# A change to a kernel

A Trainium2 kernel in raw Bass. Each change is traced through the code before it is run; then its result is given, and at the end why.

## The inputs

From the reference program:

~~~python
kernel_name = 'mk_sandwich_d2_jaxref_r8_7b5e5b'
~~~

The reference program's inputs, by name, type and shape:

~~~text
L0_attn_x: float32 [8, 256, 128]
L0_attn_w_qkv: float32 [384, 128]
L0_attn_w_out: float32 [128, 128]
L0_attn_b_out: float32 [128]
L0_attn_norm_g: float32 [1, 16, 1, 1]
L0_attn_norm_b: float32 [1, 16, 1, 1]
L0_ffn_Wqkv: float32 [6, 128, 3072]
L0_ffn_q_scale: float32 [6, 64]
L0_ffn_k_scale: float32 [6, 64]
L0_ffn_Wo: float32 [6, 1024, 128]
L0_ffn_ln_g: float32 [6, 128]
L0_ffn_ln_b: float32 [6, 128]
L0_ffn_W1: float32 [6, 128, 682]
L0_ffn_b1: float32 [6, 682]
L0_ffn_W2: float32 [6, 341, 128]
L0_ffn_b2: float32 [6, 128]
L1_attn_Wq: float32 [128, 128]
L1_attn_Wk: float32 [128, 128]
L1_attn_Wv: float32 [128, 128]
L1_attn_Wo: float32 [128, 128]
L1_attn_rel_emb: float32 [32, 16]
L1_ffn_gate_w: float32 [128, 8]
L1_ffn_gate_b: float32 [8]
L1_ffn_w1: float32 [8, 128, 512]
L1_ffn_b1: float32 [8, 512]
L1_ffn_w2: float32 [8, 512, 128]
L1_ffn_b2: float32 [8, 128]
~~~

## The kernel

This version passes the check below. Parts that the changes do not touch are left out, as marked.

~~~python
from contextlib import ExitStack
import concourse.bass as bass
from concourse import mybir
from concourse.alu_op_type import AluOpType as ALU
ACT = mybir.ActivationFunctionType
F32 = mybir.dt.float32
BF16 = mybir.dt.bfloat16
AX = mybir.AxisListType.X
P = 128
B, S, DIM, H = 8, 256, 128, 16
TOK = B * S
DEPTH = 6
ITEMS = DEPTH * B
DH = 64
PAIRS = H // 2
WIN = 32
NW = S // WIN
FF = int(DIM * 4 * 2 / 3)
FFR = FF - 2 * P
HD = DIM // H
NE, EF = 8, 512
# ... lines 22 to 28 stand in the diff
    COL[_name] = (NCONST, NCONST + _width)
    NCONST += _width
EARLY = COL["rot"][0]
LN_S1 = 0
LN_S2 = LN_S1 + 3 * (B // 2)
# ... lines 34 to 37 left out
def unit_b(j):
    return LN_S1 + (3 * j + 2 if j < B // 2 - 1 else 3 * j + 1)
# ... lines 40 to 48 stand in the diff
        eng.wait_ge(s, value)
def build(nc, a, out):
    ctx = ExitStack()
    with ctx:
        def sb(name, shape, dt=F32):
            return ctx.enter_context(nc.sbuf_tensor(name, shape, dt))
        def sem(name):
            return ctx.enter_context(nc.semaphore(name))
        bank = [ctx.enter_context(nc.psum_tensor(f"bank{i}", [P, 512], F32)) for i in range(5)]
        obank = ctx.enter_context(nc.psum_tensor("obank", [P, 2, 512], F32))
        lnbank = ctx.enter_context(nc.psum_tensor("lnbank", [P, 512], F32))
        vbank = lnbank
        cst = sb("cst", [P, NCONST])
        cbf = sb("cbf", [P, P + 2 * 512], BF16)
        def const(name):
            return cst[:, COL[name][0]:COL[name][1]]
        ident, onesm, blk = const("ident"), const("onesm"), const("blk")
        ident_bf = cbf[:, 0:P]
# ... lines 67 to 73 stand in the diff
        lnt = sb("lnt", [P, 512])
        lnv = sb("lnv", [P, 4])
        lnr = sb("lnr", [P, 4])
        wqk = sb("wqk", [P, 2 * H * DH])
        wv = sb("wv", [P, H * DH])
        wo = sb("wo", [P, PAIRS, DIM])
        w1 = sb("w1", [P, 2 * FF])
        w2 = sb("w2", [P, 3, DIM])
        lng = sb("lng", [P, DEPTH])
        lnb = sb("lnb", [P, DEPTH])
        b2c = sb("b2c", [P, DEPTH])
        b1a = sb("b1a", [P, 3, DEPTH])
# ... lines 86 to 102 stand in the diff
        mx = sb("mx", [P, 2, PAIRS])
        sh = sb("sh", [P, 2, 512])
        px = sb("px", [P, 2, 512])
        pT = sb("pT", [P, 2, 512])
        rd = sb("rd", [P, 2, PAIRS])
        ao = sb("ao", [P, 2, 512])
        aoT = sb("aoT", [P, PAIRS, S])
        ge = sb("ge", [P, 3, S])
        hT = sb("hT", [P, 3, S])
        vflat = vp[:, :, :, :].rearrange("p w q n -> p (w q n)")
# ... lines 113 to 119 stand in the diff
        s1nr, s1qg, s1o, s1y = (aoTf[:, 512 * i:512 * i + 512] for i in range(4))
        s1kv = rotf[:, 1024:2048].rearrange("p (i n) -> p i n", i=4)
        s1bd = rotf[:, 2048:2560].rearrange("p (c n) -> p c n", c=4)
        s1bv = rotf[:, 2560:2562]
# ... lines 124 to 162 left out
        ysq = sh[:, 1, :]
        yn = px[:, 0, :]
# ... lines 165 to 171 stand in the diff
        stored = sem("stored")
        vp_cleared = sem("vp_cleared")
        cleared, tab_done, masks_cast = sem("cleared"), sem("tab_done"), sem("masks_cast")
        ln_mean, ln_d, ln_sq, ln_var, ln_eps, ln_rstd, ln_wide, ln_done = (
            sem("ln_" + n) for n in ("mean", "d", "sq", "var", "eps", "rstd", "wide", "done"))
        s1 = {n: sem("s1_" + n) for n in ("wt", "wts", "xt", "x", "qkv", "sb", "g", "bd", "u", "pr", "n2",
                                          "n2m", "nr", "rn", "qg", "o", "os", "y", "ys", "x1")}
        z_ready = sem("z_ready")
# ... lines 180 to 188 stand in the diff
        o_full, rd_done, ao_done = sem("o_full"), sem("rd_done"), sem("ao_done")
        z1_done, xf_ready, ffn_in = sem("z1_done"), sem("xf_ready"), sem("ffn_in")
        ge_done, h_done = sem("ge_done"), sem("h_done")
        s3 = {n: sem("s3_" + n) for n in ("w", "proj", "part", "qk", "qm", "v", "full", "add", "mx", "px", "pn", "rdn",
                                          "ptf", "pts", "pv", "ot", "y", "ys", "u", "ub")}
        x2_ready, x3_ready = sem("x2_ready"), sem("x3_ready")
        s4 = {n: sem("s4_" + n) for n in ("gate", "xc", "xt", "xts", "d", "ex", "hf", "relu", "of", "ofr", "om", "acc",
# ... lines 196 to 202 left out
        def _(sp):
# ... lines 204 to 208 left out
            for col, name in enumerate(("L0_attn_norm_g", "L0_attn_norm_b")):
                per_head = a[name].rearrange("o h c d -> h (o c d)")
                sp.dma_start(nrm[:, col:col + 1], bass.AP(per_head.tensor, 0, [[1, H], [0, HD], [1, 1]])).then_inc(ld_s1, 16)
            sp.dma_start(relv[:, :], a["L1_attn_rel_emb"]).then_inc(ld_const, 16)
            sp.dma_start(work[:, 2], a["window_masks"].rearrange("p (r n) -> p r n", r=2)).then_inc(ld_tables, 16)
            sp.dma_start(cst[:, EARLY:], a["consts"][:, EARLY:]).then_inc(ld_tables, 16)
# ... lines 215 to 224 stand in the diff
                sp.dma_start(wo[:, :, :], a["L0_ffn_Wo"][l].rearrange("(c p) n -> p c n", p=P)).then_inc(ld_o, 16)
            def load_w1(l):
                sp.dma_start(w1[:, :], a["L0_ffn_W1"][l]).then_inc(ld_w1, 16)
# ... lines 228 to 235 stand in the diff
            load_w1(0)
            load_w2(0)
            for t, name in ((lng, "L0_ffn_ln_g"), (lnb, "L0_ffn_ln_b"), (b2c, "L0_ffn_b2")):
                sp.dma_start(t[:, :], a[name].rearrange("l p -> p l"), allow_slow_non_contiguous=True).then_inc(ld_vec, 16)
            for half, t in ((0, b1a), (1, b1g)):
                for c in range(3):
                    n = P if c < 2 else FFR
                    lo = half * FF + c * P
                    sp.dma_start(t[0:n, c, :], a["L0_ffn_b1"][:, lo:lo + n].rearrange("l p -> p l"), allow_slow_non_contiguous=True).then_inc(ld_vec, 16)
# ... lines 245 to 252 left out
            def load_xs(t, b, odd):
                wait(sp, z_ready, t + 1)
# ... lines 255 to 294 stand in the diff
                layer(l, False, False)
            layer(DEPTH - 1, False, True)
            sp.wait_ge(p_full, 8 * ITEMS)
# ... lines 298 to 300 left out
            src = a["L1_attn_Wo"].rearrange("(g j d) n -> j d g n", g=4, j=4)
# ... lines 302 to 314 left out
        def _(pe):
            def ln_mean_pe(src, w, u, b=lnbank):
                wait(pe, ln_done, u)
                nc.tensor.matmul(b[:, 0:w], onesm, src, start=True, stop=True).then_inc(ln_mean, 1)
            def ln_var_pe(w, u, b=lnbank):
                pe.wait_ge(ln_sq, u + 1)
                for i in range(w // P):
                    mm = nc.tensor.matmul(b[:, 2 * i:2 * i + 2], lnsq[:, i * P:i * P + P], onesm[:, 0:2], start=True, stop=True)
                mm.then_inc(ln_var, 1)
            def ln_wide_pe(w, u, b=lnbank):
                pe.wait_ge(ln_rstd, u + 1)
                for i in range(w // P):
                    mm = nc.tensor.matmul(b[:, i * P:i * P + P], lnr[:, i:i + 1].broadcast_to([P, P]), ident,
                                          start=True, stop=True)
                mm.then_inc(ln_wide, 1)
# ... lines 330 to 388 left out
                    nc.tensor.matmul(obank[:, 1, :], blk, s1pr, start=True, stop=True).then_inc(s1["n2"], 1)
# ... lines 390 to 400 left out
            for j in range(B // 2 + 1):
                for slot in range(9):
                    if j < B // 2:
# ... lines 404 to 427 stand in the diff
            def values(i, w, odd):
                if w == 0:
                    pe.wait_ge(ld_v, (i // B) * 16 + 16)
                wait(pe, v_done, 8 * i + 2 * w)
                for o in range(2):
                    mm = nc.tensor.matmul(vbank[64 * o:64 * o + 64, :], xs[:, odd, (2 * w + 1) * WIN:(2 * w + 3) * WIN],
# ... lines 434 to 446 stand in the diff
                        lo = r * P + w * WIN
                        keys = kT[:, 4 * g + q, :, lo:lo + 2 * WIN].rearrange("p o (s j) -> p o s j", s=2)
                        mm = nc.tensor.matmul(s[WIN * w:WIN * w + WIN, q * P:q * P + P], qT[:, 4 * g + q, lo:lo + WIN],
                                              keys if w % 2 else keys[:, :, ::-1, :], start=False, stop=True,
                                              skip_group_check=True)
                mm.then_inc(sc_full, 1)
            def turn_probs(i, k):
                pe.wait_ge(px_done, 4 * i + k + 1)
                wait(pe, pt_done, 8 * i + PT_PROBS[k])
                for q in range(4):
                    mm = nc.tensor.transpose(bank[4][:, q * P:q * P + P], px[:, k % 2, q * P:q * P + P], ident)
                mm.then_inc(pt_full, 1)
            def weigh(i, k):
# ... lines 460 to 464 left out
                for q in range(4):
                    for w in range(4):
                        mm = nc.tensor.matmul(obank[WIN * w:WIN * w + WIN, q // 2, (q % 2) * VB:(q % 2) * VB + VB],
                                              pT[:, k % 2, q * P + w * WIN:q * P + w * WIN + WIN],
                                              vp[:, 4 * r + w, 4 * g + q, :], start=True, stop=True)
                mm.then_inc(o_full, 1)
            def turn_out(i, k):
                pe.wait_ge(ao_done, 4 * i + k + 1)
                pe.wait_ge(pt_done, 8 * i + PT_OUT[k])
# ... lines 474 to 559 stand in the diff
            step(2, 0, True, True, True, False)
# ... lines 561 to 709 left out
        def _(act):
            def ln_sq_act(w, u):
                act.wait_ge(ln_d, u + 1)
                nc.scalar.activation(lnsq[:, 0:w], lnd[:, 0:w], ACT.Square).then_inc(ln_sq, 1)
# ... lines 714 to 724 left out
            def attend1(j, slot):
# ... lines 726 to 734 left out
                if slot == 5:
                    act.wait_ge(s1["o"], j + 1)
                    for bb in range(2):
                        last = nc.scalar.activation(s1o[:, bb * 256:bb * 256 + 256], obank[:, 0, bb * 256:bb * 256 + 256],
                                                    ACT.Identity, bias=s1bv[:, bb:bb + 1], scale=nrm[:, 0:1])
                    last.then_inc(s1["os"], 1)
# ... lines 741 to 745 left out
            for j in range(B // 2 + 1):
                for slot in range(9):
# ... lines 748 to 772 stand in the diff
                    last = nc.scalar.copy(qT[:, pairs, r * P:r * P + P], src)
                else:
                    lo = WIN + r * P
                    nc.scalar.copy(kT[0:64, pairs, 0, lo:lo + P], src[0:64])
                    last = nc.scalar.copy(kT[64:P, pairs, 1, lo:lo + P], src[64:P])
                last.then_inc(t_done, 1)
            def exps(i, k):
                act.wait_ge(sh_done, 4 * i + k + 1)
                wait(act, pt_full, 8 * i + (PT_PROBS[k - 2] + 1 if k >= 2 else PT_PROBS[k + 2] - 7))
                nc.scalar.activation(px[:, k % 2, :], sh[:, k % 2, :], ACT.Exp).then_inc(px_done, 1)
            def take_probs(i, k):
                act.wait_ge(pt_full, 8 * i + PT_PROBS[k] + 1)
                wait(act, o_full, 4 * i + k - 1)
                nc.scalar.copy(pT[:, k % 2, :], bank[4][:, :]).then_inc(pt_done, 1)
            def take_out(i, k):
                r, g = k // 2, k % 2
                act.wait_ge(pt_full, 8 * i + PT_OUT[k] + 1)
                if k == 0:
                    wait(act, po_full, i)
                nc.scalar.copy(aoT[:, 4 * g:4 * g + 4, r * P:r * P + P],
                               bank[4][:, :].rearrange("p (a n) -> p a n", a=4)).then_inc(pt_done, 1)
# ... lines 794 to 840 stand in the diff
            step(1, 1, True, True, False, False)
# ... lines 842 to 929 left out
        def _(dve):
            tt, red = nc.vector.tensor_tensor, nc.vector.tensor_reduce
            def ln_d_dve(src, w, u, b=lnbank):
                dve.wait_ge(ln_mean, u + 1)
                tt(lnd[:, 0:w], src, b[:, 0:w], ALU.subtract).then_inc(ln_d, 1)
            def ln_eps_dve(w, u, b=lnbank):
                dve.wait_ge(ln_var, u + 1)
                nc.vector.tensor_scalar(lnv[:, 0:w // P], b[:, 0:2 * (w // P)].rearrange("p (i o) -> p i o", o=2)[:, :, 0],
                                        1e-5, None, ALU.add).then_inc(ln_eps, 1)
            def ln_out_dve(dst, w, u, b=lnbank):
                dve.wait_ge(ln_wide, u + 1)
                tt(dst, lnd[:, 0:w], b[:, 0:w], ALU.mult).then_inc(ln_done, 1)
# ... lines 942 to 989 left out
                    nc.vector.tensor_scalar(s1n2, obank[:, 1, :], 1e-24, None, ALU.max).then_inc(s1["n2m"], 1)
# ... lines 991 to 1006 left out
            nc.vector.tensor_copy(maskv, work[:, 2]).then_inc(masks_cast, 1)
            dve.wait_ge(ld_vec, 16 * 11)
            rotc = const("rot").rearrange("p (k r d) -> p k r d", k=4, r=2)
            for k in range(2):
                scale = scales[:, k, :, :]
                tt(tab[:, :, 2 * k, :, :], rotc[:, 2 * k].unsqueeze(1).broadcast_to([P, DEPTH, 2, DH]),
# ... lines 1013 to 1044 stand in the diff
                wait(dve, px_done, 4 * i + k - 1)
                tt(heads(sh[:, k % 2, :]), heads(bank[b][:, :]), mx[:, k % 2, :].unsqueeze(2).broadcast_to([P, PAIRS, DH]),
                   ALU.subtract).then_inc(sh_done, 1)
            def divide_out(i, k):
                b = k % 2
                dve.wait_ge(o_full, 4 * i + k + 1)
                o = obank[:, :, 0:2 * VB].rearrange("p c (h n) -> p c h n", n=DH + 1)
                nc.vector.reciprocal(rd[:, b, :].rearrange("p (c h) -> p c h", c=2), o[:, :, :, DH]).then_inc(rd_done, 1)
                dve.wait_ge(rd_done, 4 * i + k + 1)
                wait(dve, pt_full, 8 * i + (PT_OUT[k - 2] + 1 if k >= 2 else PT_OUT[k + 2] - 7))
                tt(ao[:, b, :].rearrange("p (c h n) -> p c h n", c=2, h=4), o[:, :, :, 0:DH],
                   rd[:, b, :].rearrange("p (c h) -> p c h", c=2).unsqueeze(3).broadcast_to([P, 2, 4, DH]),
                   ALU.mult).then_inc(ao_done, 1)
            def add_attention(i):
                dve.wait_ge(po_full, i + 1)
                z = Z[:, i % B, :]
# ... lines 1061 to 1111 stand in the diff
            step(3, 1, True, True, True)
            with dve.Fori(4, ITEMS - 1, 2) as t:
# ... lines 1114 to 1277 left out
        @block.gpsimd
        def _(pool):
# ... lines 1280 to 1312 stand in the diff
            step(3, 1, True, True, True)
            with pool.Fori(4, ITEMS - 1, 2) as t:
# ... lines 1315 to 1323 left out
            for k in (0, 2):
                src = s3w[:, k * P:k * P + P].rearrange("p (h o d) -> p h o d", o=2, d=HD // 2)
                dst = s3w[:, k * P + P:k * P + 2 * P].rearrange("p (h o d) -> p h o d", o=2, d=HD // 2)
                nc.gpsimd.tensor_scalar(dst[:, :, 0, :], src[:, :, 1, :], -1.0, None, ALU.mult)
                last = nc.gpsimd.tensor_copy(dst[:, :, 1, :], src[:, :, 0, :])
# ... lines 1329 to 1373 left out
def constants():
# ... lines 1375 to 1383 left out
    half = np.arange(0, DH, 2, dtype=f)
# ... lines 1385 to 1390 left out
    scale = base[None, :] ** power[:, None]
    scale = np.concatenate([scale, scale], -1).astype(f)
    sign = np.where(np.arange(DH) < DH // 2, -1.0, 1.0).astype(f)
    cos, sin = np.cos(freqs), np.sin(freqs)
    inv = f(1.0) / scale
    rot = np.stack([cos * scale * f(8), sin * scale * sign * f(8), cos * inv, sin * inv * sign])
# ... lines 1397 to 1400 left out
    cos, sin, down = np.cos(emb), np.sin(emb), f(1.0 / math.sqrt(HD))
# ... lines 1402 to 1407 left out
    c["onehot"][bucket, np.arange(384)] = 1.0
    c["onehot"][:, dist < 0] = 0.0
    c["neg"] = np.tile(np.where(dist < 0, -1e9, 0.0).astype(f), (P, 1))
    e = np.arange(NE)
# ... lines 1412 to 1418 stand in the diff
    def own_first(m):
        return np.concatenate([m[:, WIN:], m[:, :WIN]], 1)
    tile = np.tile(np.concatenate([own_first(hidden), hidden] * 2, 0), (1, PAIRS))
    first = tile.copy()
    first[0:WIN] = np.tile(own_first(np.where(key < 0, -1e30, hidden)), (1, PAIRS))
# ... lines 1424 to 1444 left out
~~~

## The check

Each version is built for the chip and then run in the instruction-level simulator with its race detector on. The run must end, and the outputs must be finite and agree with the reference within bounds. A version can fail by a data race, a semaphore race, a deadlock, NaN or inf, wrong values, a read of memory that it has not written, or a refusal by the build. The simulator fills memory that was never written with NaN and refuses most reads of bytes that still belong to an earlier tile.

## Change 1, to the kernel above

~~~diff
--- before.py
+++ after.py
@@ -22,7 +22,7 @@
 VB = 2 * (DH + 1)
 KW = WIN + S
 WIDTHS = [("ident", P), ("onesm", P), ("blk", P), ("headm", H), ("onehot", 384), ("neg", 384), ("ones", WIN),
-          ("mhalf", PAIRS), ("rot", 4 * 2 * DH), ("rope", 4 * S), ("lower", NE * NE), ("upper", NE * NE)]
+          ("mhalf", H), ("rot", 4 * 2 * DH), ("rope", 4 * S), ("lower", NE * NE), ("upper", NE * NE)]
 COL = {}
 NCONST = 0
 for _name, _width in WIDTHS:
@@ -40,9 +40,9 @@
 JOBS = [job for n in range(0, H, 4)
         for job in ((0, range(n, n + 4)), (1, range(n, n + 2)), (1, range(n + 2, n + 4)))]
 NJ = len(JOBS)
-SC_BANK = (3, 2, 2, 3)
-PT_PROBS = (0, 1, 4, 5)
-PT_OUT = (2, 3, 6, 7)
+LAG = 4
+PT_PROBS = (0, 2, 4, 6)
+PT_OUT = (1, 3, 5, 7)
 GATE_OPS, TAIL_OPS = 13, 6
 def wait(eng, s, value):
     if not isinstance(value, int) or value > 0:
@@ -67,7 +67,8 @@
         maskv = cbf[:, P:].rearrange("p (r n) -> p r n", r=2)
         X = sb("X", [P, B, S])
         Z = sb("Z", [P, B, S])
-        work = sb("work", [P, 4, 2, 512])
+        qk = sb("qk", [P, 16, 512])
+        work = qk[:, 8:16, :].rearrange("p (k a) n -> p k a n", k=4)
         xin = work[:, 0:2].rearrange("p k a (i m) -> p (k a i) m", m=DIM)
         lnd = sb("lnd", [P, 512])
         lnsq = sb("lnsq", [P, 512])
@@ -86,17 +87,15 @@
         b1g = sb("b1g", [P, 3, DEPTH])
         scales = sb("scales", [P, 2, DEPTH, DH])
         tab = sb("tab", [P, DEPTH, 4, 2, DH])
-        touch = sb("touch", [P, 8])
         xs = sb("xs", [P, 2, KW])
         xf = sb("xf", [P, S])
-        sq = work[:, 0]
-        n2 = sb("n2", [P, 2, PAIRS])
-        n2m = sb("n2m", [P, 2, PAIRS])
-        rn = sb("rn", [P, 2, PAIRS])
+        n2 = sb("n2", [P, 2, H])
+        n2m = sb("n2m", [P, 2, H])
+        rn = sb("rn", [P, 2, H])
         qn = work[:, 1]
         t1 = work[:, 2]
         t2 = work[:, 3]
-        rot = sb("rot", [P, 8, 512])
+        rot = qk[:, 0:8, :]
         qT = sb("qT", [P, PAIRS, S])
         kT = sb("kT", [P, PAIRS, 2, KW])
         vp = sb("vp", [P, NW, PAIRS, VB])
@@ -113,7 +112,11 @@
         qTf = qT[:, :, :].rearrange("p a t -> p (a t)")
         aoTf = aoT[:, :, :].rearrange("p a t -> p (a t)")
         kTf = kT[:, :, :, :].rearrange("p a b t -> p (a b t)")
-        rotf = rot[:, :, :].rearrange("p c n -> p (c n)")
+        rotf = rot.rearrange("p c n -> p (c n)")
+        def square_of(c):
+            return 8 + 2 * ((c // 2) % 2) + c % 2
+        def swapped_of(c):
+            return 12 + 2 * ((c // 2) % 2) + c % 2
         w1raw = rotf[:, 0:512].rearrange("p (c m) -> p c m", c=4)
         w1t = rotf[:, 512:1024]
         s1xn, s1q, s1pr, s1n2 = (qTf[:, 512 * i:512 * i + 512] for i in range(4))
@@ -165,7 +168,8 @@
         outs = px[:, 1, :]
         ld_tables = sem("ld_tables")
         ld_const, ld_x, ld_s1, ld_vec = sem("ld_const"), sem("ld_x"), sem("ld_s1"), sem("ld_vec")
-        ld_q, ld_k, ld_v = sem("ld_q"), sem("ld_k"), sem("ld_v")
+        ld_qk = [[sem(f"ld_{n}{half}") for half in range(2)] for n in "qk"]
+        ld_v = sem("ld_v")
         ld_o, ld_w1, ld_w2 = sem("ld_o"), sem("ld_w1"), sem("ld_w2")
         ld_s3, ld_s4, ld_gate = sem("ld_s3"), sem("ld_s4"), sem("ld_gate")
         rel_in = sem("rel_in")
@@ -180,9 +184,9 @@
         xs_ready = sem("xs_ready")
         p_full, v_full, t_full = sem("p_full"), sem("v_full"), sem("t_full")
         v_even = [sem("v_even0"), sem("v_even1")]
-        raw_done, v_done, t_done = sem("raw_done"), sem("v_done"), sem("t_done")
+        v_done, t_done = sem("v_done"), sem("t_done")
         sq_done, n2_done, n2_raw, rn_done = sem("sq_done"), sem("n2_done"), sem("n2_raw"), sem("rn_done")
-        qn_done, t1_done, t2_done, rot_done = sem("qn_done"), sem("t1_done"), sem("t2_done"), sem("rot_done")
+        parts_done, sum_done, rot_done = sem("parts_done"), sem("sum_done"), sem("rot_done")
         sc_full, po_full, hd_full, ct_full = sem("sc_full"), sem("po_full"), sem("hd_full"), sem("ct_full")
         mx_done, sh_done, px_done = sem("mx_done"), sem("sh_done"), sem("px_done")
         pt_full, pt_done = sem("pt_full"), sem("pt_done")
@@ -215,10 +219,9 @@
             for k, name in enumerate(("L0_ffn_q_scale", "L0_ffn_k_scale")):
                 sp.dma_start(scales[:, k, :, :].rearrange("p l d -> p (l d)"),
                              a[name].rearrange("l d -> (l d)").partition_broadcast(P)).then_inc(ld_vec, 16)
-            def load_q(l):
-                sp.dma_start(wqk[:, 0:H * DH], a["L0_ffn_Wqkv"][l, :, 0:H * DH]).then_inc(ld_q, 16)
-            def load_k(l):
-                sp.dma_start(wqk[:, H * DH:2 * H * DH], a["L0_ffn_Wqkv"][l, :, H * DH:2 * H * DH]).then_inc(ld_k, 16)
+            def load_qk(l, kind, half):
+                lo = kind * H * DH + half * 512
+                sp.dma_start(wqk[:, lo:lo + 512], a["L0_ffn_Wqkv"][l, :, lo:lo + 512]).then_inc(ld_qk[kind][half], 16)
             def load_v(l):
                 sp.dma_start(wv[:, :], a["L0_ffn_Wqkv"][l, :, 2 * H * DH:3 * H * DH]).then_inc(ld_v, 16)
             def load_o(l):
@@ -228,8 +231,9 @@
             def load_w2(l):
                 sp.dma_start(w2[:, 0:2, :], a["L0_ffn_W2"][l, 0:2 * P, :].rearrange("(c p) n -> p c n", p=P)).then_inc(ld_w2, 16)
                 sp.dma_start(w2[0:FFR, 2, :], a["L0_ffn_W2"][l, 2 * P:FF, :]).then_inc(ld_w2, 16)
-            load_q(0)
-            load_k(0)
+            for half in range(2):
+                for kind in range(2):
+                    load_qk(0, kind, half)
             load_v(0)
             sp.wait_ge(cleared, 1)
             load_o(0)
@@ -255,40 +259,48 @@
                 wait(sp, v_full, 4 * t - 4)
                 sp.dma_start(xs[0:64, odd, WIN:KW], Z[0:64, b, :]).then_inc(xs_ready, 16)
                 sp.dma_start(xs[64:P, odd, WIN + 1:KW], Z[64:P, b, 0:S - 1]).then_inc(xs_ready, 16)
-            def spread_values(t, j):
-                sp.wait_ge(v_done, 8 * t + 2 * j + 2)
-                for slot, w in ((0, 2 * j), (1, 2 * j + 2)):
-                    for o in range(2):
-                        if w < NW:
-                            rows = slice(64 * o + WIN * slot, 64 * o + WIN * slot + WIN)
-                            sp.dma_start(vp[rows, w].rearrange("p q n -> p (q n)"),
-                                         vp[rows, 2 * j + 1].rearrange("p q n -> p (q n)")).then_inc(v_even[w // 4], 16)
+            def spread_values(t, j, slot):
+                w = 2 * j + 2 * slot
+                for o in range(2):
+                    rows = slice(64 * o + WIN * slot, 64 * o + WIN * slot + WIN)
+                    sp.dma_start(vp[rows, w].rearrange("p q n -> p (q n)"),
+                                 vp[rows, 2 * j + 1].rearrange("p q n -> p (q n)")).then_inc(v_even[w // 4], 16)
             def layer(l, first, last):
                 for n in range(B):
                     t = l * B + n
-                    spread_values(t, 0)
+                    sp.wait_ge(v_done, 8 * t + 2)
+                    spread_values(t, 0, 0)
+                    spread_values(t, 0, 1)
                     if n == B - 1 and not last:
-                        sp.wait_ge(p_full, 8 * t + 6)
-                        load_q(l + 1)
+                        for kind in range(2):
+                            sp.wait_ge(p_full, 8 * t + 5 + kind)
+                            load_qk(l + 1, kind, 0)
                     if n < B - 1 or not last:
                         load_xs(t + 1, (n + 1) % B, (n + 1) % 2)
-                    spread_values(t, 1)
+                    sp.wait_ge(v_done, 8 * t + 4)
+                    spread_values(t, 1, 0)
+                    wait(sp, o_full, 4 * t)
+                    spread_values(t, 1, 1)
                     if n == B - 1 and not last:
-                        sp.wait_ge(p_full, 8 * t + 8)
-                        load_k(l + 1)
-                    if n == 0 and not first:
-                        sp.wait_ge(po_full, t)
-                        load_o(l)
+                        for kind in range(2):
+                            sp.wait_ge(p_full, 8 * t + 7 + kind)
+                            load_qk(l + 1, kind, 1)
                     if n == 1 and not first:
                         sp.wait_ge(hd_full, 3 * t - 3)
                         load_w1(l)
                         sp.wait_ge(ct_full, t - 1)
                         load_w2(l)
-                    spread_values(t, 2)
+                    sp.wait_ge(v_done, 8 * t + 6)
+                    spread_values(t, 2, 0)
+                    spread_values(t, 2, 1)
                     if n == B - 1 and not last:
                         sp.wait_ge(v_full, 4 * t + 4)
                         load_v(l + 1)
-                    spread_values(t, 3)
+                    if n == 0 and not first:
+                        sp.wait_ge(po_full, t)
+                        load_o(l)
+                    sp.wait_ge(v_done, 8 * t + 8)
+                    spread_values(t, 3, 0)
             load_xs(0, 0, 0)
             layer(0, True, False)
             with sp.Fori(1, DEPTH - 1) as l:
@@ -404,24 +416,23 @@
                         attend1(j, slot)
                     norm_units(j, slot)
             def projection(t, s, odd):
-                r, kind, half = s // 4, (s // 2) % 2, s % 2
+                r, half, kind = s // 4, (s // 2) % 2, s % 2
                 if s == 0:
                     pe.wait_ge(xs_ready, 32 * t + 32)
-                    pe.wait_ge(ld_q, (t // B) * 16 + 16)
-                if s == 2:
-                    pe.wait_ge(ld_k, (t // B) * 16 + 16)
-                wait(pe, t_done, 8 * t + s - 2)
-                if isinstance(t, int) and (t, s) == (0, 2):
-                    pe.wait_ge(raw_done, 1)
+                if s < 4:
+                    pe.wait_ge(ld_qk[kind][half], (t // B) * 16 + 16)
+                wait(pe, t_done, 8 * t + s - LAG)
+                if isinstance(t, int) and t == 0 and 2 <= s <= LAG:
+                    pe.wait_ge(parts_done, s - 1)
                 lo = kind * H * DH + half * 512
                 nc.tensor.matmul(bank[s % 2][:, :], xs[:, odd, WIN + r * P:WIN + r * P + P], wqk[:, lo:lo + 512],
                                  start=True, stop=True).then_inc(p_full, 1)
             def turn(i, c, s, last=False):
-                pe.wait_ge(rot_done, 8 * i + c + 1)
-                if last:
+                pe.wait_ge(rot_done, 4 * i + c // 2 + 1)
+                if last and s >= 1:
                     pe.wait_ge(t_done, 8 * i + c - 1)
                 else:
-                    pe.wait_ge(raw_done, 8 * i + c + 2)
+                    pe.wait_ge(parts_done, 8 * i + min(c + LAG, 8))
                 for q in range(4):
                     mm = nc.tensor.transpose(bank[(s + 1) % 2][:, q * P:q * P + P], rot[:, c, q * P:q * P + P], ident)
                 mm.then_inc(t_full, 1)
@@ -434,13 +445,11 @@
                                           wv[:, :].rearrange("p (a o d) -> p o a d", o=2, d=DH)[:, o],
                                           start=True, stop=True)
                 mm.then_inc(v_full, 1)
-            def scores(i, k, *free):
+            def scores(i, k):
                 r, g = k // 2, k % 2
-                if g == 0:
-                    pe.wait_ge(t_done, 8 * i + 4 * r + 4)
-                for bank_free, count in free:
-                    wait(pe, bank_free, count)
-                s = bank[SC_BANK[k]]
+                pe.wait_ge(t_done, 8 * i + 2 * k + 2)
+                wait(pe, sh_done, 4 * i + k)
+                s = bank[3]
                 nc.tensor.matmul(s[:, :], ident_bf, maskv[:, r, :], start=True, stop=False, skip_group_check=True)
                 for q in range(4):
                     for w in range(4):
@@ -474,86 +483,68 @@
                 for q in range(4):
                     mm = nc.tensor.transpose(bank[4][:, q * P:q * P + P], ao[:, k % 2, q * P:q * P + P], ident)
                 mm.then_inc(pt_full, 1)
-            def project_out(i, part, next_scores):
-                if part == 0:
-                    pe.wait_ge(pt_done, 8 * i + 8)
-                    pe.wait_ge(ld_o, (i // B) * 16 + 16)
-                    if next_scores:
-                        pe.wait_ge(sh_done, 4 * i + 6)
-                for c in range(4 * part, 4 * part + 4):
+            def project_out(i):
+                pe.wait_ge(pt_done, 8 * i + 8)
+                pe.wait_ge(ld_o, (i // B) * 16 + 16)
+                pe.wait_ge(z_ready, B + i)
+                for c in range(PAIRS):
                     mm = nc.tensor.matmul(bank[2][:, 0:S], wo[:, c, :], aoT[:, c, :], start=(c == 0), stop=(c == PAIRS - 1))
-                if part == 1:
-                    mm.then_inc(po_full, 1)
-            def hidden(i, c, next_scores):
+                mm.then_inc(po_full, 1)
+            def hidden(i, c):
                 if c == 0:
                     pe.wait_ge(ffn_in, i + 1)
                     pe.wait_ge(ld_w1, (i // B) * 16 + 16)
-                if c == 2:
-                    pe.wait_ge(h_done, 3 * i + 1)
-                elif next_scores:
-                    pe.wait_ge(sh_done, 4 * i + 7 + c)
-                elif c == 1:
-                    pe.wait_ge(z_ready, B + i)
+                else:
+                    pe.wait_ge(h_done, 3 * i + c)
                 n = P if c < 2 else FFR
                 for half in range(2):
-                    mm = nc.tensor.matmul(bank[2 + c % 2][0:n, half * S:half * S + S], w1[:, half * FF + c * P:half * FF + c * P + n],
+                    mm = nc.tensor.matmul(bank[2][0:n, half * S:half * S + S], w1[:, half * FF + c * P:half * FF + c * P + n],
                                           lnt[:, S:2 * S], start=True, stop=True)
                 mm.then_inc(hd_full, 1)
-            def contract(i, next_scores):
+            def contract(i):
                 pe.wait_ge(h_done, 3 * i + 3)
                 pe.wait_ge(ld_w2, (i // B) * 32 + 32)
-                if next_scores:
-                    pe.wait_ge(sh_done, 4 * i + 9)
                 for c in range(3):
-                    mm = nc.tensor.matmul(bank[3][:, 0:S], w2[:, c, :], hT[:, c, :], start=(c == 0), stop=(c == 2))
+                    mm = nc.tensor.matmul(bank[2][:, 0:S], w2[:, c, :], hT[:, c, :], start=(c == 0), stop=(c == 2))
                 mm.then_inc(ct_full, 1)
             def step(t, odd, p0, p1, p2, p3=True):
                 i, f = t - 1, t - 2
                 for s in range(8):
                     if p0:
                         projection(t, s, odd)
-                    if s in (4, 5, 6) and p2:
-                        hidden(f, s - 4, p1)
-                    if s == 1 and p2:
-                        pe.wait_ge(xf_ready, f + 1)
-                        pe.wait_ge(z_ready, B + f)
-                        ln_mean_pe(xf[:, :], S, LN_S2 + f, bank[3])
-                    if s == 0 and p2:
-                        project_out(f, 1, p1)
-                    if s == 2 and p1:
-                        scores(i, 2, (sh_done, 4 * i + 2), (z1_done, i))
+                    if s in (0, 2, 4) and p1:
+                        scores(i, s // 2 + 1)
                     if s == 6 and p0:
-                        scores(t, 0, (sh_done, 4 * t), *([(h_done, 3 * f + 2)] if p2 else []))
-                    if s == 7 and p0:
-                        scores(t, 1, (sh_done, 4 * t - 1), *([(h_done, 3 * f + 3)] if p2 else []))
-                    if s >= 2 and p0:
-                        turn(t, s - 2, s)
-                    if s < 2 and p1:
-                        turn(i, s + 6, s, s == 1 and not p0)
-                    if s == 3 and p1:
-                        scores(i, 3, (ln_done, LN_S2 + i) if p2 else (sh_done, 4 * i + 1))
-                    if s == 5 and p0:
-                        values(t, 1, odd)
-                    if s in (0, 1, 4, 5) and p1:
-                        weigh(i, (0, 1, 0, 0, 2, 3)[s])
-                    if s in (0, 3, 4) and p1:
-                        turn_probs(i, (1, 0, 0, 2, 3)[s])
-                    if s in (1, 2, 5, 6) and p1:
-                        turn_out(i, (0, 0, 1, 0, 0, 2, 3)[s])
-                    if s == 1 and p2:
-                        ln_var_pe(S, LN_S2 + f, bank[3])
-                    if s == 7 and p2:
-                        contract(f, p0)
-                    if s in (3, 7) and p0:
+                        scores(t, 0)
+                    if s in (3, 5, 7) and p0:
                         values(t, s // 2 - 1, odd)
                     if s == 1 and p1:
                         values(i, 3, 1 - odd)
-                    if s == 2 and p2:
-                        ln_wide_pe(S, LN_S2 + f, bank[3])
+                    if s in (4, 5, 6) and p2:
+                        hidden(f, s - 4)
+                    if s == 7 and p2:
+                        contract(f)
+                    if s in (1, 3, 5) and p1:
+                        turn_probs(i, s // 2 + 1)
                     if s == 7 and p0:
                         turn_probs(t, 0)
-                    if s == 7 and p1:
-                        project_out(i, 0, p0)
+                    if s >= LAG and p0:
+                        turn(t, s - LAG, s)
+                    if s < LAG and p1:
+                        turn(i, s + 8 - LAG, s, not p0)
+                    if s % 2 == 0 and p1:
+                        weigh(i, s // 2)
+                    if s % 2 == 1 and p1:
+                        turn_out(i, s // 2)
+                    if s == 0 and p2:
+                        project_out(f)
+                    if s == 1 and p2:
+                        pe.wait_ge(xf_ready, f + 1)
+                        ln_mean_pe(xf[:, :], S, LN_S2 + f, bank[2])
+                    if s == 2 and p2:
+                        ln_var_pe(S, LN_S2 + f, bank[2])
+                    if s == 3 and p2:
+                        ln_wide_pe(S, LN_S2 + f, bank[2])
             pe.wait_ge(masks_cast, 1)
             step(0, 0, True, False, False, False)
             step(1, 1, True, True, False, False)
@@ -748,25 +739,23 @@
                     if j < B // 2:
                         attend1(j, slot)
                     norm_units(j, slot)
-            def take_raw(t, s):
+            def squares(t, s):
                 act.wait_ge(p_full, 8 * t + s + 1)
-                wait(act, n2_raw, 8 * t + s - 1)
-                nc.scalar.activation(sq[:, s % 2, :], bank[s % 2][:, :], ACT.Square).then_inc(sq_done, 1)
-                wait(act, t_full, 8 * t + s - 7)
-                nc.scalar.copy(rot[:, s, :], bank[s % 2][:, :]).then_inc(raw_done, 1)
-            def take_values(i, j, odd):
+                wait(act, n2_raw, 4 * t + s // 2 - 1)
+                nc.scalar.activation(qk[:, square_of(s), :], bank[s % 2][:, :], ACT.Square).then_inc(sq_done, 1)
+            def take_values(i, j):
                 act.wait_ge(v_full, 4 * i + j + 1)
-                if j < 2:
-                    wait(act, o_full, 4 * i - 2 + 2 * j)
-                src = vbank[64 * odd:64 * odd + 64, :].rearrange("p (a d) -> p a d", d=DH)
-                cols = slice(odd * (DH + 1), odd * (DH + 1) + DH)
-                lo = 64 * odd
-                nc.scalar.copy(vp[lo:lo + 64, 2 * j + 1, :, cols], src).then_inc(v_done, 1)
+                if j < 3:
+                    wait(act, o_full, 4 * i - 2 + j)
+                for o in (1, 0):
+                    lo = 64 * o
+                    src = vbank[lo:lo + 64, :].rearrange("p (a d) -> p a d", d=DH)
+                    cols = slice(o * (DH + 1), o * (DH + 1) + DH)
+                    nc.scalar.copy(vp[lo:lo + 64, 2 * j + 1, :, cols], src).then_inc(v_done, 1)
             def take_turned(i, c, s):
-                r, kind, half = c // 4, (c // 2) % 2, c % 2
+                r, half, kind = c // 4, (c // 2) % 2, c % 2
                 act.wait_ge(t_full, 8 * i + c + 1)
-                if c in (0, 2):
-                    wait(act, sc_full, 4 * i - 2 + c)
+                wait(act, sc_full, 4 * i + half - (3 if c in (0, 2) else 1))
                 src = bank[(s + 1) % 2][:, :].rearrange("p (a n) -> p a n", a=4)
                 pairs = slice(4 * half, 4 * half + 4)
                 if kind == 0:
@@ -794,47 +783,41 @@
             def gelu(i, c):
                 n = P if c < 2 else FFR
                 act.wait_ge(hd_full, 3 * i + c + 1)
-                nc.scalar.activation(ge[0:n, c, :], bank[2 + c % 2][0:n, S:2 * S], ACT.Gelu,
+                nc.scalar.activation(ge[0:n, c, :], bank[2][0:n, S:2 * S], ACT.Gelu,
                                      bias=b1g[0:n, c, bass.ds(i // B, 1)]).then_inc(ge_done, 1)
             def step(t, odd, p0, p1, p2, p3=True):
                 i, f = t - 1, t - 2
                 for s in range(8):
                     if p0:
-                        take_raw(t, s)
-                    if s == 3 and p1:
-                        exps(i, 2)
+                        squares(t, s)
+                    if s in (3, 5, 7) and p0:
+                        take_values(t, s // 2 - 1)
+                    if s == 1 and p1:
+                        take_values(i, 3)
+                    if s == 2 and p2:
+                        ln_sq_act(S, LN_S2 + f)
+                    if s in (5, 6) and p2:
+                        gelu(f, s - 4)
+                    if s in (1, 3, 5) and p1:
+                        take_probs(i, s // 2 + 1)
                     if s == 7 and p0:
+                        take_probs(t, 0)
+                    if s >= LAG and p0:
+                        take_turned(t, s - LAG, s)
+                    if s < LAG and p1:
+                        take_turned(i, s + 8 - LAG, s)
+                    if s % 2 == 1 and p1:
+                        take_out(i, s // 2)
+                    if s in (0, 2, 4) and p1:
+                        exps(i, s // 2 + 1)
+                    if s == 6 and p0:
                         exps(t, 0)
-                    if s >= 2 and p0:
-                        take_turned(t, s - 2, s)
-                    if s < 2 and p1:
-                        take_turned(i, s + 6, s)
-                    if s in (4, 5, 6) and p2:
-                        gelu(f, s - 4)
-                    if s == 0 and p2:
+                    if s == 1 and p2:
                         act.wait_ge(z1_done, f + 1)
                         nc.scalar.copy(xf[0:64, :], Z[0:64, f % B, :])
                         nc.scalar.copy(xf[64:P, 1:S], Z[64:P, f % B, 0:S - 1]).then_inc(xf_ready, 1)
-                    if s == 1 and p2:
-                        ln_sq_act(S, LN_S2 + f)
-                    if s in (4, 6) and p0:
-                        take_values(t, s // 2 - 2, 1)
-                    if s in (0, 2) and p1:
-                        take_values(i, s // 2 + 2, 1)
-                    if s in (0, 3, 4) and p1:
-                        take_probs(i, (1, 0, 0, 2, 3)[s])
-                    if s == 7 and p0:
-                        take_probs(t, 0)
-                    if s in (1, 2, 5, 6) and p1:
-                        take_out(i, (0, 0, 1, 0, 0, 2, 3)[s])
-                    if s == 3 and p1:
-                        exps(i, 3)
-                    if s == 7 and p0:
-                        exps(t, 1)
-                    if s in (3, 5, 7) and p0:
-                        take_values(t, s // 2 - 1, 0)
-                    if s == 1 and p1:
-                        take_values(i, 3, 0)
+                    if s == 4 and p2:
+                        gelu(f, 0)
             act.wait_ge(cleared, 1)
             act.wait_ge(ld_vec, 16 * 11)
             step(0, 0, True, False, False, False)
@@ -1013,32 +996,30 @@
                    scale.unsqueeze(2).broadcast_to([P, DEPTH, 2, DH]), ALU.mult)
                 for lo, other in ((0, DH // 2), (DH // 2, 0)):
                     last = tt(tab[:, :, 2 * k + 1, :, lo:lo + DH // 2],
-                              rotc[:, 2 * k + 1, :, lo:lo + DH // 2].unsqueeze(1).broadcast_to([P, DEPTH, 2, DH // 2]),
-                              scale[:, :, other:other + DH // 2].unsqueeze(2).broadcast_to([P, DEPTH, 2, DH // 2]), ALU.mult)
+                              rotc[:, 2 * k + 1, :, other:other + DH // 2].unsqueeze(1).broadcast_to([P, DEPTH, 2, DH // 2]),
+                              scale[:, :, lo:lo + DH // 2].unsqueeze(2).broadcast_to([P, DEPTH, 2, DH // 2]), ALU.mult)
             last.then_inc(tab_done, 1)
             dve.wait_ge(tab_done, 1)
             def heads(ap):
                 return ap.rearrange("p (h d) -> p h d", d=DH)
-            def norms(t, c):
+            def parts(t, c):
+                r, kind = c // 4, c % 2
                 dve.wait_ge(sq_done, 8 * t + c + 1)
-                red(n2[:, c % 2, :], heads(sq[:, c % 2, :]), AX, ALU.add).then_inc(n2_raw, 1)
-                dve.wait_ge(n2_raw, 8 * t + c + 1)
-                nc.vector.tensor_scalar(n2m[:, c % 2, :], n2[:, c % 2, :], 1e-24, None, ALU.max).then_inc(n2_done, 1)
-            def normalise(t, c):
-                r, kind = c // 4, (c // 2) % 2
-                dve.wait_ge(raw_done, 8 * t + c + 1)
-                dve.wait_ge(rn_done, 8 * t + c + 1)
-                tt(heads(qn[:, c % 2, :]), heads(rot[:, c, :]), rn[:, c % 2, :].unsqueeze(2).broadcast_to([P, PAIRS, DH]),
-                   ALU.mult).then_inc(qn_done, 1)
-                dve.wait_ge(qn_done, 8 * t + c + 1)
-                cos = tab[:, bass.ds(t // B, 1), 2 * kind, r, :].broadcast_to([P, PAIRS, DH])
-                tt(heads(t1[:, c % 2, :]), heads(qn[:, c % 2, :]), cos, ALU.mult).then_inc(t1_done, 1)
-            def rotated(t, c):
-                dve.wait_ge(t1_done, 8 * t + c + 1)
-                dve.wait_ge(t2_done, 8 * t + c + 1)
-                tt(rot[:, c, :], t1[:, c % 2, :], t2[:, c % 2, :], ALU.add).then_inc(rot_done, 1)
+                wait(dve, t_full, 8 * t + c - 7)
+                wait(dve, sum_done, 4 * t + c // 2 - 1)
+                both = slice(c, swapped_of(c) + 1, swapped_of(c) - c)
+                table = tab[:, bass.ds(t // B, 1), 2 * kind:2 * kind + 2, r, :].rearrange("p l o d -> p o l d")
+                tt(qk[:, both, :].rearrange("p o (h d) -> p o h d", d=DH),
+                   heads(bank[c % 2][:, :]).unsqueeze(1).broadcast_to([P, 2, PAIRS, DH]),
+                   table.broadcast_to([P, 2, PAIRS, DH]), ALU.mult).then_inc(parts_done, 1)
+            def norms(t, m):
+                lo = square_of(2 * m)
+                red(n2[:, m % 2, :], qk[:, lo:lo + 2, :].rearrange("p a (h d) -> p (a h) d", d=DH), AX, ALU.add).then_inc(n2_raw, 1)
+                dve.wait_ge(n2_raw, 4 * t + m + 1)
+                wait(dve, rn_done, 4 * t + m - 1)
+                nc.vector.tensor_scalar(n2m[:, m % 2, :], n2[:, m % 2, :], 1e-24, None, ALU.max).then_inc(n2_done, 1)
             def shift_scores(i, k):
-                b = SC_BANK[k]
+                b = 3
                 dve.wait_ge(sc_full, 4 * i + k + 1)
                 red(mx[:, k % 2, :], heads(bank[b][:, :]), AX, ALU.max).then_inc(mx_done, 1)
                 dve.wait_ge(mx_done, 4 * i + k + 1)
@@ -1061,51 +1042,45 @@
                 tt(z, z, bank[2][:, 0:S], ALU.add).then_inc(z1_done, 1)
             def scale_norm(i):
                 l = bass.ds(i // B, 1)
-                ln_out_dve(lnt[:, 0:S], S, LN_S2 + i, bank[3])
+                ln_out_dve(lnt[:, 0:S], S, LN_S2 + i, bank[2])
                 dve.wait_ge(ln_done, i + (LN_S2 + 1))
                 nc.vector.tensor_scalar(lnt[:, S:2 * S], lnt[:, 0:S], lng[:, l], lnb[:, l], ALU.mult, ALU.add).then_inc(ffn_in, 1)
             def gate(i, c):
                 l = bass.ds(i // B, 1)
                 n = P if c < 2 else FFR
                 dve.wait_ge(ge_done, 3 * i + c + 1)
-                nc.vector.scalar_tensor_tensor(out=hT[0:n, c, :], in0=bank[2 + c % 2][0:n, 0:S], scalar=b1a[0:n, c, l],
+                nc.vector.scalar_tensor_tensor(out=hT[0:n, c, :], in0=bank[2][0:n, 0:S], scalar=b1a[0:n, c, l],
                                                in1=ge[0:n, c, :], op0=ALU.add, op1=ALU.mult).then_inc(h_done, 1)
             def add_feed_forward(i):
                 dve.wait_ge(ct_full, i + 1)
                 z = Z[:, i % B, :]
-                nc.vector.scalar_tensor_tensor(out=z, in0=bank[3][:, 0:S], scalar=b2c[:, bass.ds(i // B, 1)], in1=z, op0=ALU.add,
+                nc.vector.scalar_tensor_tensor(out=z, in0=bank[2][:, 0:S], scalar=b2c[:, bass.ds(i // B, 1)], in1=z, op0=ALU.add,
                                                op1=ALU.add).then_inc(z_ready, 1)
             def step(t, odd, p0, p1, p2, p3=True):
                 i, f = t - 1, t - 2
                 for s in range(8):
+                    if s == 0 and p3:
+                        add_feed_forward(t - 3)
+                    if s == 1 and p2:
+                        add_attention(f)
+                    if s == 3 and p2:
+                        ln_eps_dve(S, LN_S2 + f, bank[2])
+                    if s == 4 and p2:
+                        scale_norm(f)
                     if s in (5, 6, 7) and p2:
                         gate(f, s - 5)
-                    if s == 1 and p2:
-                        ln_d_dve(xf[:, :], S, LN_S2 + f, bank[3])
+                    if p0:
+                        parts(t, s)
                     if s == 2 and p2:
-                        ln_eps_dve(S, LN_S2 + f, bank[3])
-                    if s >= 1 and p0:
-                        normalise(t, s - 1)
-                    if s == 0 and p1:
-                        normalise(i, 7)
-                    if s == 0 and p2:
-                        add_attention(f)
-                    if p0:
-                        norms(t, s)
-                    if s in (0, 1, 4, 5) and p1:
-                        divide_out(i, (0, 1, 0, 0, 2, 3)[s])
-                    if s in (2, 3) and p1:
-                        shift_scores(i, s)
-                    if s in (6, 7) and p0:
-                        shift_scores(t, s - 6)
-                    if s == 0 and p3:
-                        add_feed_forward(t - 3)
-                    if s >= 1 and p0:
-                        rotated(t, s - 1)
-                    if s == 0 and p1:
-                        rotated(i, 7)
-                    if s == 2 and p2:
-                        scale_norm(f)
+                        ln_d_dve(xf[:, :], S, LN_S2 + f, bank[2])
+                    if s in (0, 2, 4) and p1:
+                        shift_scores(i, s // 2 + 1)
+                    if s == 6 and p0:
+                        shift_scores(t, 0)
+                    if s % 2 == 1 and p0:
+                        norms(t, s // 2)
+                    if s % 2 == 0 and p1:
+                        divide_out(i, s // 2)
             step(0, 0, True, False, False, False)
             step(1, 1, True, True, False, False)
             step(2, 0, True, True, True, False)
@@ -1280,33 +1255,31 @@
             tt = nc.gpsimd.tensor_tensor
             nc.gpsimd.memset(vp[:, :, :, :], 0.0).then_inc(vp_cleared, 1)
             pool.wait_ge(ld_const, 32)
-            def inverse_norms(t, c):
-                pool.wait_ge(n2_done, 8 * t + c + 1)
-                tt(rn[:, c % 2, :], n2m[:, c % 2, :], const("mhalf"), ALU.pow).then_inc(rn_done, 1)
-            def sines(t, c):
-                r, kind = c // 4, (c // 2) % 2
-                pool.wait_ge(qn_done, 8 * t + c + 1)
-                tt(touch[:, c:c + 1], const("mhalf")[:, 0:1], const("mhalf")[:, 0:1], ALU.mult)
-                swapped = qn[:, c % 2, :].rearrange("p (h o d) -> p h o d", o=2, d=DH // 2)[:, :, ::-1, :]
-                sin = tab[:, bass.ds(t // B, 1), 2 * kind + 1, r, :].rearrange("p l (o d) -> p l o d", o=2)\
-                    .broadcast_to([P, PAIRS, 2, DH // 2])
-                tt(t2[:, c % 2, :].rearrange("p (h o d) -> p h o d", o=2, d=DH // 2), swapped, sin, ALU.mult).then_inc(t2_done, 1)
+            def rotate(t, m):
+                pair = rot[:, 2 * m:2 * m + 2, :]
+                lo = swapped_of(2 * m)
+                pool.wait_ge(parts_done, 8 * t + 2 * m + 2)
+                halves = "p a (h o d) -> p (a h) o d"
+                direct = pair.rearrange(halves, o=2, d=DH // 2)
+                swapped = qk[:, lo:lo + 2, :].rearrange(halves, o=2, d=DH // 2)[:, :, ::-1, :]
+                tt(direct, direct, swapped, ALU.add).then_inc(sum_done, 1)
+                pool.wait_ge(n2_done, 4 * t + m + 1)
+                tt(rn[:, m % 2, :], n2m[:, m % 2, :], const("mhalf"), ALU.pow).then_inc(rn_done, 1)
+                pool.wait_ge(sum_done, 4 * t + m + 1)
+                pool.wait_ge(rn_done, 4 * t + m + 1)
+                whole = pair.rearrange("p a (h d) -> p (a h) d", d=DH)
+                tt(whole, whole, rn[:, m % 2, :].unsqueeze(2).broadcast_to([P, H, DH]), ALU.mult).then_inc(rot_done, 1)
             def inverse_deviations(w, u):
                 pool.wait_ge(ln_eps, u + 1)
                 tt(lnr[:, 0:w // P], lnv[:, 0:w // P], const("mhalf")[:, 0:w // P], ALU.pow).then_inc(ln_rstd, 1)
             for u in range(LN_S1, LN_S2):
                 inverse_deviations(512, u)
-            pool.wait_ge(tab_done, 1)
             def step(t, odd, p0, p1, p2, p3=True):
-                for s in range(8):
-                    if s == 2 and p2:
+                for m in range(4):
+                    if p0:
+                        rotate(t, m)
+                    if m == 0 and p2:
                         inverse_deviations(S, t - 2 + LN_S2)
-                    if s >= 1 and p0:
-                        sines(t, s - 1)
-                    if s == 0 and p1:
-                        sines(t - 1, 7)
-                    if p0:
-                        inverse_norms(t, s)
             step(0, 0, True, False, False, False)
             step(1, 1, True, True, False, False)
             step(2, 0, True, True, True, False)
@@ -1412,7 +1385,7 @@
     c["lower"] = np.tile((e[None, :] < e[:, None]).astype(f).reshape(1, -1), (P, 1))
     c["upper"] = np.tile((e[None, :] > e[:, None]).astype(f).reshape(1, -1), (P, 1))
     c["ones"] = np.ones((P, WIN), f)
-    c["mhalf"] = np.full((P, PAIRS), -0.5, f)
+    c["mhalf"] = np.full((P, H), -0.5, f)
     packed = np.concatenate([c[n].astype(f) for n, _ in WIDTHS], 1)
     q, key = np.arange(WIN)[:, None], np.arange(2 * WIN)[None, :] - WIN
     hidden = np.where((key > q) | (key < q - WIN), -1e30, 0.0)
~~~

### Trace

1. Diff in order.
   - `mhalf` becomes H wide. `SC_BANK` is removed, `LAG = 4` is added, and `PT_PROBS`/`PT_OUT` alternate.
   - `rot`, `work` and the squares become slots of one `qk` [P,16,512] buffer; `touch` goes; `n2`, `n2m`, `rn` widen to H.
   - `ld_q`/`ld_k` split into `ld_qk[kind][half]`. `raw_done`, `qn_done`, `t1_done`, `t2_done` go; `parts_done`, `sum_done` come.
   - SP: loads per half, `spread_values` per slot.
   - PE: `projection` order is r, half, kind; `turn` lags by 4; scores live in `bank[3]`, feed-forward in `bank[2]`.
   - ACT: `squares` replaces `take_raw`; values are taken in pairs.
   - DVE: `parts` reads PSUM and writes two `qk` slots; `norms` works per pair; the sine table's halves are exchanged.
   - Pool: `rotate` adds, takes the power and scales.

2. Slots. `square_of` gives 8,9,10,11,8,9,10,11 for c=0..7; `swapped_of` gives 12..15 twice. The slice `slice(c, swapped_of(c) + 1, swapped_of(c) - c)` is (0,13,12) for c=0, naming 0 and 12, and (7,16,8) for c=7, naming 7 and 15. Every slice holds exactly two entries inside 16.

3. Sine algebra. Does exchanging before or after the multiplication agree? The product now is raw[d]·T[d], and Pool adds its exchanged half, raw[d']·T[d']. The table holds `rotc[other]*scale[lo]`, so T[d'] is rotc[d]·scale[d'], the old coefficient. The norm factor is one number per head and may come last. The values agree.

4. Operand legality. `parts` has output [P,2,8,64], in0 from PSUM broadcast over two, in1 from SBUF: one PSUM input only, as the Trainium skill's PSUM page requires of VectorE. Pool's `rotate` touches only `qk`, `n2m`, `rn` and `cst`, all SBUF. `mhalf` at width 16 serves both the [P,16] power and the smaller `lnr` use.

5. Square and product slots reused. `squares(t, s)` waits `n2_raw` for 4t+s//2-1, the reduction of the pair two back, which used those slots. `parts` waits `sum_done` 4t+c//2-1, the addition of the pair two back, for its swapped slot, and `t_full` 8t+c-7, the transpose of `rot[:, c]` in the previous item. `norms` follows `parts(t, 2m+1)` on DVE, which already waited both squares. `n2m` is guarded by `rn_done` 4t+m-1. These counts close.

6. Banks 0 and 1 at the start. Projection s writes `bank[s % 2]`; turn c at slot s writes `bank[(s + 1) % 2]`, the bank that projection s-1 filled. At t=0, projection 2 waits `parts_done` 1, projection 3 waits 2, projection 4 waits 3: each covers the previous owner. At s=4, `turn(0, 0, 4)` writes bank 1 and waits `parts_done` min(4,8)=4, covering parts 3. Projection 5 then waits `t_done` 1. At s=7, turn 3 waits 7, covering parts 6 in bank 0. Correct throughout item 0.

7. Banks 0 and 1 across items. For s<4 with p0, `turn(i, s + 8 - LAG, s, not p0)` has c=s+4 and last=False, so it waits `8 * i + min(c + LAG, 8)`, which is 8i+8 = 8t. The bank it overwrites holds projection(t, s-1), which `parts(t, s-1)` reads; finishing that read is count 8t+s. At s=0, 8t suffices. At s=1, 2, 3 the needed counts are 8t+1, 8t+2, 8t+3, and the wait stays at 8t. Does another wait supply the order?

8. s=1, t=1: `turn(0,5,1)` writes bank 0, read by `parts(1,0)`. Before it PE runs `turn_probs(i,1)`, waiting `px_done` 4i+2. `exps(i,1)` waited `sh_done` 4i+2, and DVE issues `shift_scores(i,1)` after `parts(t,0)` in slot 0. VectorE is strict FIFO per the Trainium skill's TensorE page. This one is covered indirectly.

9. s=3: `turn(0,7,3)` writes bank 0, read by `parts(1,2)`. `turn_probs(i,2)` waits `px_done` 4i+3, hence `shift_scores(i,2)`, issued after `parts(t,2)`. Covered likewise.

10. s=2: `turn(0,6,2)` writes bank 1, read by `parts(1,1)`. Waits on PE up to there:
   - `projection(1,2)`: `t_done` 8+2-4=6, from `take_turned(0,5,1)`. That ACT copy follows `squares(1,1)`, `take_values(0,3)` and `take_probs(0,1)`, none of which waits for `parts(1,1)`.
   - `scores(0,2)`: `t_done` 6 and `sh_done` 2; the latter reaches only `shift_scores(0,1)`, DVE slot 0.
   - `turn_out(0,0)` in slot 1: `ao_done` 1, from `divide_out(0,0)`, DVE slot 0.
   - `turn` itself: `rot_done` 4, from `rotate(0,3)`, whose inputs are all of item 0; and `parts_done` 8.
   - `weigh(i,1)` and the `ln_var_pe` call come after the turn in the slot.
   With p2, `xf_ready` reaches `add_attention(f)`, which DVE issues just before `parts(t,1)`, not after. The ld_qk waits concern loads only.

11. Reverse direction: could `parts(1,1)` be ordered after the transpose? It waits `sq_done` 10, `t_full` 8+1-7=2 and `sum_done` 3. None reaches transpose (0,6), which is `t_full` 7. The read of bank 1 by VectorE and the write by TensorE are therefore ordered by nothing. The Trainium skill's PSUM page says such a pair on one bank and quadrant is a collision that hardware does not arbitrate. The same pair recurs in each step with p0 and p1.

12. Remaining cycles, briefly. `project_out(f)` needs `z_ready` B+f, given by `add_feed_forward(t-3)` at DVE slot 0, whose `contract` ran in the previous step. `hidden(f,1)` waits `h_done` from the gate at DVE slot 5, fed by `gelu(f,0)` at the end of ACT slot 4. `shift_scores(i,3)` finishes from scores issued in slot 4. No cycle appears. The first `w1raw` and `s1kv` uses of `rotf` lie partly in left-out lines.

13. Weighing. The arithmetic, slot counts and feed-forward chain hold. The capped count in `turn` leaves the slot-2 transpose of the previous item unordered against `parts(t, 1)` on bank 1, from step 1 onward. The missing order is independent of timing, so a race detector is expected to report it before any value is compared.

Verdict before the run: it fails with a data race (chance of passing: 5 in 100).

### Result

The version deadlocked.

~~~text
DeadlockException: Deadlock detected!
simulate(): machine quiescent with 19 timeline(s) still parked — deadlock:
  core 0 I-115: parked on SemWait { wait: SyncWait { sync_type: semaphore, id: 157, ant_name: Some("v_done"), wait_mode: sem_ge_imm, wait_value: Some(10), wait_reg: None }, receive_overhead_ns: 0 }
  core 0 I-1315: parked on SemWait { wait: SyncWait { sync_type: semaphore, id: 174, ant_name: Some("pt_done"), wait_mode: sem_ge_imm, wait_value: Some(2), wait_reg: None }, receive_overhead_ns: 29 }
  core 0 I-5359: parked on SemWait { wait: SyncWait { sync_type: semaphore, id: 173, ant_name: Some("pt_full"), wait_mode: sem_ge_imm, wait_value: Some(3), wait_reg: None }, receive_overhead_ns: 8 }
[cut]
~~~

## Trying a fix

The cut message parks PE on `pt_done` 2, ACT on `pt_full` 3 and SP on `v_done` 10. In step 1, slot 1, `turn_probs(0, 1)` waits `pt_done` `PT_PROBS[1]` = 2, whose second increment is `take_out(0, 0)`. That needs `turn_out(0, 0)`, placed later on PE; ACT's `take_probs(0, 1)`, also before `take_out`, waits `pt_full` 3. SP's 10 follows from the stalled engines. The new `PT_PROBS`/`PT_OUT` alternate probabilities and outputs, but the new slot order puts probabilities first. Slot 7 repeats the slip: `turn_probs(t, 0)` needs 8t before `turn_out(i, 3)`. Both engines must issue outputs first; renumbering would also need a count across items. The separate race of steps 10 and 11 needs the uncapped `parts_done` count.

~~~diff
--- before.py
+++ after.py
@@ -433,5 +433,5 @@
                     pe.wait_ge(t_done, 8 * i + c - 1)
                 else:
-                    pe.wait_ge(parts_done, 8 * i + min(c + LAG, 8))
+                    pe.wait_ge(parts_done, 8 * i + c + LAG)
                 for q in range(4):
                     mm = nc.tensor.transpose(bank[(s + 1) % 2][:, q * P:q * P + P], rot[:, c, q * P:q * P + P], ident)
@@ -525,4 +525,6 @@
                     if s == 7 and p2:
                         contract(f)
+                    if s % 2 == 1 and p1:
+                        turn_out(i, s // 2)
                     if s in (1, 3, 5) and p1:
                         turn_probs(i, s // 2 + 1)
@@ -535,6 +537,4 @@
                     if s % 2 == 0 and p1:
                         weigh(i, s // 2)
-                    if s % 2 == 1 and p1:
-                        turn_out(i, s // 2)
                     if s == 0 and p2:
                         project_out(f)
@@ -799,4 +799,6 @@
                     if s in (5, 6) and p2:
                         gelu(f, s - 4)
+                    if s % 2 == 1 and p1:
+                        take_out(i, s // 2)
                     if s in (1, 3, 5) and p1:
                         take_probs(i, s // 2 + 1)
@@ -807,6 +809,4 @@
                     if s < LAG and p1:
                         take_turned(i, s + 8 - LAG, s)
-                    if s % 2 == 1 and p1:
-                        take_out(i, s // 2)
                     if s in (0, 2, 4) and p1:
                         exps(i, s // 2 + 1)
~~~

Bank 4 now passes through probabilities 0, output 0, probabilities 1, output 1 and so on, matching both tuples on PE and ACT. Each output's `divide_out` belongs to the preceding slot, so the earlier position adds no cycle. The uncapped wait reaches `parts(t, s - 1)`, which precedes every item PE still has to issue; the final item uses `t_done` from slot 1 on. The remaining risk is a hidden fault in later stages that reuse `qk`, or in the left-out waits of `weigh`. Chance of passing: 82 in 100.

The patched version passed the check.

The run confirms the repair: with outputs ahead of probabilities on both engines, the program ends and its values agree; the patched version was not run on a chip. The patch cures the deadlock and keeps the change; it alters only the issue order of these calls within a slot and the `parts_done` count that `turn` waits for. No run tested the `parts_done` hunk alone, so the pass does not prove that it was needed; the code supports it. No other place to mend shows in the printed lines.

## Why change 1 failed

The rule comes from the code: a count that an engine waits for must be reachable without an instruction queued behind that wait. When two engines hand one bank back and forth, both must issue its uses in the order that the counts number. Before the change, the tables `(0, 1, 4, 5)` and `(2, 3, 6, 7)` matched the issue order. A chip would hang too; the Trainium skill's hang page names unsatisfiable semaphore waits as a cause.

The trace in hindsight. Step 8 stopped short. Its order for bank 0 holds, but it followed "`turn_probs(i,1)`, waiting `px_done` 4i+2" and passed over the next line of that function, `wait(pe, pt_done, 8 * i + PT_PROBS[k])`. Step 9 passed over the same line for `turn_probs(i,2)`. Step 1 had noted that the tables alternate, but no step numbered the uses of `bank[4]`. Step 10 listed `turn_out(0,0)` without its place in the slot. Step 12's "No cycle appears" is false: that step looked at the feed-forward chain and `shift_scores(i,3)`, not at the turns on `bank[4]`.

Step 13 also ranked wrongly. PE parks in slot 1, so the slot-2 transpose is never issued and its race could not be met first. That race, traced in steps 7, 10 and 11, likely is real, but no run tested it alone. The patched version does not have it: `8 * i + c + LAG` gives 10 for i=0 and c=6, which covers `parts(1, 1)`.

To carry over. When a change renumbers the turns on a shared PSUM bank, write the new sequence out and compare it with the issue order on each engine that waits on those counts. Check every wait in a function, not only the one that carries the data.
